# A change to a kernel

A Trainium2 kernel in Tile. Each change is traced through the code before it is run; then its result is given, and at the end why.

## The inputs

From the reference program:

~~~python
kernel_name = 'mk_recurrent_d1_jaxref_r8_f6554f'
_drawn_inputs = setup_inputs
def setup_inputs(seed: int=0):
    np.random.seed(seed)
    _w = jnp.asarray
    def _L0_attn_setup():
        import jax, jax.numpy as jnp
        import numpy as np
        B, L, D = (2, 256, 256)
        H, G, E = (16, 4, 128)
        KV = H // G
        OUT = D
        key = jax.random.key(seed)
        ks = jax.random.split(key, 12)
        s_in = 1.0 / np.sqrt(D)
        s_o = 1.0 / np.sqrt(H * E)
        return {'x': jax.random.normal(ks[0], (B, L, D), jnp.float32), 'Wq': jax.random.normal(ks[1], (D, H * E), jnp.float32) * s_in, 'bq': jnp.zeros((H * E,), jnp.float32), 'Wk': jax.random.normal(ks[2], (D, KV * E), jnp.float32) * s_in, 'bk': jnp.zeros((KV * E,), jnp.float32), 'Wv': jax.random.normal(ks[3], (D, KV * E), jnp.float32) * s_in, 'bv': jnp.zeros((KV * E,), jnp.float32), 'Wo': jax.random.normal(ks[4], (H * E, OUT), jnp.float32) * s_o, 'bo': jnp.zeros((OUT,), jnp.float32), 'gamma': jnp.ones((OUT,), jnp.float32), 'beta': jnp.zeros((OUT,), jnp.float32)}
    _L0_attn_in = _L0_attn_setup()
    def _L0_ffn_setup():
        import jax, jax.numpy as jnp
        import numpy as np
        HIDDEN = 256
        INTER = 1024
        BATCH, LOCAL_SEQ = (2, 512)
        key = jax.random.key(seed)
        k1, k2, k3 = jax.random.split(key, 3)
        h_shard = jax.random.normal(k1, (BATCH, LOCAL_SEQ, HIDDEN), dtype=jnp.float32)
        w_gate_up = jax.random.normal(k2, (2 * INTER, HIDDEN), dtype=jnp.float32) * 0.02
        w_down = jax.random.normal(k3, (HIDDEN, INTER), dtype=jnp.float32) * 0.02
        return {'h_shard': h_shard, 'w_gate_up': w_gate_up, 'w_down': w_down}
    _L0_ffn_in = _L0_ffn_setup()
    _d = {'L0_attn_x': _L0_attn_in['x'], 'L0_attn_Wq': _L0_attn_in['Wq'], 'L0_attn_bq': _L0_attn_in['bq'], 'L0_attn_Wk': _L0_attn_in['Wk'], 'L0_attn_bk': _L0_attn_in['bk'], 'L0_attn_Wv': _L0_attn_in['Wv'], 'L0_attn_bv': _L0_attn_in['bv'], 'L0_attn_Wo': _L0_attn_in['Wo'], 'L0_attn_bo': _L0_attn_in['bo'], 'L0_attn_gamma': _L0_attn_in['gamma'], 'L0_attn_beta': _L0_attn_in['beta'], 'L0_ffn_w_gate_up': _L0_ffn_in['w_gate_up'], 'L0_ffn_w_down': _L0_ffn_in['w_down']}
    _x0 = _d['L0_attn_x']
    _d['L0_attn_x'] = jax.random.normal(jax.random.fold_in(jax.random.key(seed), 1), (4, 512, 256), dtype=_x0.dtype)
    del _x0
    return _d
def setup_inputs(seed=0):
    import zlib
    import numpy as np
    out = dict(_drawn_inputs(seed))
    spreads = {'L0_attn_bq': (0.0, 0.8),
     'L0_attn_bk': (0.0, 0.8),
     'L0_attn_bv': (0.0, 0.8),
     'L0_attn_bo': (0.0, 0.8),
     'L0_attn_gamma': (1.0, 0.6),
     'L0_attn_beta': (0.0, 0.8)}
    factors = {'L0_attn_Wq': 8.0,
     'L0_attn_Wk': 8.0,
     'L0_attn_Wv': 8.0,
     'L0_attn_Wo': 8.0,
     'L0_ffn_w_gate_up': 2.798}
    for name, (base, spread) in spreads.items():
        noise = np.random.default_rng([zlib.crc32(name.encode()), seed]).standard_normal(out[name].shape)
        drawn = base * np.exp(spread * noise) if base else spread * noise
        out[name] = jnp.asarray(drawn.astype(out[name].dtype))
    for name, factor in factors.items():
        out[name] = (out[name] * factor).astype(out[name].dtype)
    return out
~~~

## The kernel

This version passes the check below.

~~~python
import math
from contextlib import ExitStack, contextmanager, nullcontext
import concourse.bass as bass
import concourse.tile as tile
from concourse import mybir
from concourse.bass import ds, ts
from concourse.masks import make_identity
from concourse._compat import with_exitstack
F32 = mybir.dt.float32
F32R = mybir.dt.float32r
AF = mybir.ActivationFunctionType
ALU = mybir.AluOpType
PSUM = bass.MemoryType.PSUM
DRAM = bass.MemoryType.DRAM
P = 128
EPS = 1e-5
S = 32
MASK = -1e9
HIGHEST = 3.4028235e38
TUNE = {'a0': 0.119, 'a1': 0.3, 's0': 0.673, 's1': 0.335, 't0': 0.293, 't1': 0.231, 'w0': 0.519, 'w1': 0.5, 'o0': -0.076, 'o1': 0.537, 'gelu_at': (0, 1), 'gelu_pos': 0.0, 'fin_g': 1, 'fin_pos': 0.616, 'gelu_behind': 'ctx', 'qd': (1, 2, 1, 0), 'l0': 0.295, 'l1': 0.095, 'l2': 0.234, 'end': {'tab': -1.229, 'T1': 0.136, 'W1': 0.362, 'T0': 0.1, 'W0': 1.019, 'Ob': 0.072, 'Obs': 0.05, 'O1': 0.6, 'O1s': 0, 'O0': 1.0199999999999998, 'key': 'ctx', 'keyb': 'pT', 'G3': 0.1, 'F3': 0.101, 'Gb': 0.5, 'Fb': 0.65, 'vec': True}}
@with_exitstack
def kernel_body(
    ctx: ExitStack,
    tc: tile.TileContext,
    x: bass.AP,
    wq: bass.AP,
    bqT: bass.AP,
    wk: bass.AP,
    bkT: bass.AP,
    wv: bass.AP,
    bvT: bass.AP,
    wo: bass.AP,
    bo: bass.AP,
    gamma: bass.AP,
    beta: bass.AP,
    wguT: bass.AP,
    wdT: bass.AP,
    out: bass.AP,
):
    nc = tc.nc
    B, L, D = x.shape
    E = bqT.shape[0]
    H = bqT.shape[1]
    KV = bkT.shape[1]
    G = H // KV
    INTER = wdT.shape[0]
    NT = L // P
    ND = D // P
    NI = INTER // P
    assert E == P and L == 512 and KV * E == 512 and G == 4 and ND == 2
    SCALE = 1.0 / math.sqrt(E)
    const = ctx.enter_context(tc.tile_pool(name="const", bufs=1))
    work = ctx.enter_context(tc.tile_pool(name="work", bufs=2))
    psum = ctx.enter_context(tc.tile_pool(name="psum", bufs=2, space=PSUM))
    dram = ctx.enter_context(tc.tile_pool(name="dram", bufs=1, space=DRAM))
    latest = {}
    @contextmanager
    def behind(*keys):
        with ExitStack() as stack:
            for k in keys:
                for ins in latest[k]:
                    stack.enter_context(tc.issue_after(ins.ins))
            yield
    def pair(tag, bufs, name, n=512):
        return work.tile([P, 2, n], F32R, tag=tag, bufs=bufs, name=name)
    def split_psum(dst, src, bias=None):
        hi, lo = dst[:, 0], dst[:, 1]
        if bias is None:
            first = nc.scalar.copy(hi, src)
            second = nc.vector.tensor_tensor(lo, src, hi.bitcast(F32), ALU.subtract)
        else:
            first = nc.scalar.activation(hi, src, AF.Identity, bias=bias)
            second = nc.vector.scalar_tensor_tensor(lo, src, bias, hi.bitcast(F32), ALU.add, ALU.subtract)
        return first, second
    def product(out_ap, lhs, rhs, first, last, **kw):
        nc.tensor.matmul(out_ap, lhs[0], rhs[0], start=first, stop=False, **kw)
        nc.tensor.matmul(out_ap, lhs[0], rhs[1], start=False, stop=False, **kw)
        nc.tensor.matmul(out_ap, lhs[1], rhs[0], start=False, stop=last, **kw)
    mhalf = const.tile([P, NT], F32, name="mhalf")
    nc.gpsimd.memset(mhalf, -0.5)
    warm = const.tile([P, 1], F32, name="warm")
    nc.scalar.activation(warm, mhalf[:, 0:1], AF.Silu)
    def split_sbuf(dst, src, hi_on, lo_on):
        if hi_on is nc.scalar:
            nc.scalar.copy(dst[0], src)
        else:
            hi_on.tensor_scalar(dst[0], src, 1.0, 1.0, ALU.mult, ALU.mult)
        lo_on.tensor_tensor(dst[1], src, dst[0].bitcast(F32), ALU.subtract)
    def load_w(name, views, hi_on=None, lo_on=None):
        st = work.tile([P, 1024], F32, tag="stage", bufs=2, name=f"st_{name}")
        at = 0
        for v in views:
            n = math.prod(v.shape[1:])
            dst = st[:, ds(at, n)]
            if len(v.shape) == 3:
                dst = dst.rearrange("p (a n) -> p a n", a=v.shape[1])
            nc.sync.dma_start(dst, v)
            at += n
        w = work.tile([P, 2, 1024], F32R, tag="w", bufs=10, name=f"w_{name}")
        n = 512
        for k in range(1024 // n):
            split_sbuf(
                (w[:, 0, ts(k, n)], w[:, 1, ts(k, n)]), st[:, ts(k, n)], hi_on or nc.gpsimd, lo_on or nc.gpsimd
            )
        return w
    p_tiles = [const.tile([P, NT, L], F32, name=f"p{k}") for k in range(2)]
    def clear(p, n):
        for t in range(NT - 1):
            nc.gpsimd.memset(p[:, t, ds(n - P + (t + 1) * S, P - (t + 1) * S)], 0.0)
    def load_x(b):
        if b < 2:
            t = work.tile([P, NT, D], F32, tag="xT", bufs=2, name=f"x_{b}")
        else:
            t = p_tiles[0][:, ts(b - 2, 2)].rearrange("p a n -> p (a n)").rearrange("p (t d) -> p t d", d=D)
        if b > 0:
            nc.sync.dma_start(t, x[b].rearrange("(t p) d -> p t d", p=P))
        return t
    gu_v = wguT.rearrange("(c p) (u f) -> c p u f", p=P, u=2)
    wd_v = wdT.rearrange("(f p) n -> p f n", p=P)
    wq_v = wq.rearrange("(c p) (r g e) -> c g p r e", p=P, r=G, g=KV)
    wo_v = wo.rearrange("(r g e) n -> g e r n", r=G, g=KV)
    xs = {0: load_x(0)}
    st_first = work.tile([P, ND, 2, 2, P], F32, tag="stage", bufs=2, name="st_gu0")
    def load_first(f):
        for c in range(ND):
            nc.sync.dma_start(st_first[:, c, :, f], gu_v[c][:, :, ts(f, P)])
    for t in range(0, NT, 2):
        for k in range(2):
            nc.sync.dma_start(xs[0][:, t + k], x[0, ts(t + k, P)])
        load_first(t // 2)
    w_first = work.tile([P, 2, 1024], F32R, tag="w", bufs=10, name="w_gu0")
    def split_first(f, lo_on=None):
        v = w_first.rearrange("p s (c u f n) -> p s c u f n", c=ND, u=2, f=2)
        for c in range(ND):
            split_sbuf((v[:, 0, c, :, f], v[:, 1, c, :, f]), st_first[:, c, :, f], nc.scalar, lo_on or nc.gpsimd)
    ident = const.tile([P, P], F32, name="ident")
    make_identity(nc, ident)
    warm_up = psum.tile([P, P], F32, tag="y0", bufs=1, name="warm_up")
    for _ in range(16):
        nc.tensor.transpose(warm_up, ident, ident)
    mv = const.tile([P, B, NT, 2], F32, name="mv")
    rstd = const.tile([P, B, NT], F32, name="rstd")
    def moments(dst, src, name):
        st = work.tile([P, nc.vector.BN_STATS_DIM], F32, tag="st", bufs=4, name=name)
        nc.vector.bn_stats(st, src)
        nc.vector.bn_aggr(dst, st)
    def inverse_root(dst, var):
        nc.vector.tensor_scalar(dst, var, EPS, 1.0, ALU.add, ALU.mult)
        nc.gpsimd.tensor_tensor(dst, dst, mhalf[:, : dst.shape[1]], ALU.pow)
    def stats(b, t0, t1):
        for t in range(t0, t1):
            moments(mv[:, b, t], xs[b][:, t], f"st_{b}_{t}")
        inverse_root(rstd[:, b, t0:t1], mv[:, b, t0:t1, 1])
    xT_dram = [dram.tile([P, ND, 2, L], F32, tag=f"xT{b}", name=f"xT_dram_{b}") for b in range(B)]
    fin_dram = [dram.tile([P, NT, 3, D], F32, tag=f"fin{b}", name=f"fin_dram_{b}") for b in range(B)]
    def normed(b, t):
        xn = work.tile([P, D], F32, tag="xn", bufs=2, name=f"xn_{b}_{t}")
        nc.vector.tensor_scalar(
            xn, xs[b][:, t], mv[:, b, t, 0:1], rstd[:, b, t : t + 1], ALU.subtract, ALU.mult
        )
        nc.sync.dma_start(fin_dram[b][:, t, 0], xn)
        return xn
    xT = {}
    def transposed(b, t):
        if t == 0:
            xT[b] = [pair("pt", 4, f"xT_{b}_{c}") for c in range(ND)]
        xn = [normed(b, t), normed(b, t + 1)]
        pt = psum.tile([P, ND, 2, P], F32, tag="t", bufs=2, name=f"pxt_{b}_{t}")
        for c in range(ND):
            for k in range(2):
                nc.tensor.transpose(pt[:, c, k], xn[k][:, ts(c, P)], ident)
        for c in range(ND):
            dst = xT[b][c][:, :, ds(t * P, 2 * P)]
            latest["xT"] = split_psum(dst, pt[:, c].rearrange("p k q -> p (k q)"))
        if t + 2 == NT:
            for c in range(ND):
                nc.sync.dma_start(xT_dram[b][:, c], xT[b][c].bitcast(F32))
    def reload(b):
        xT[b] = [pair("xT", 2, f"xT_{b}_{c}_again") for c in range(ND)]
        for c in range(ND):
            nc.sync.dma_start(xT[b][c].bitcast(F32), xT_dram[b][:, c])
    def x_pair(b, c):
        return xT[b][c][:, 0], xT[b][c][:, 1]
    stats(0, 0, 1)
    stats(0, 1, 2)
    stats(0, 2, 3)
    stats(0, 3, 4)
    transposed(0, 0)
    split_first(0)
    transposed(0, 2)
    split_first(1)
    wgu = [w_first]
    mask = const.tile([P, L], F32, name="mask")
    nc.gpsimd.memset(mask, 0.0)
    for r in range(G):
        nc.gpsimd.affine_select(
            out=mask[ts(r, S), ds(L - S, S)],
            in_=mask[ts(r, S), ds(L - S, S)],
            compare_op=ALU.is_ge,
            fill=MASK / SCALE,
            base=0,
            pattern=[[-1, S]],
            channel_multiplier=1,
        )
    for s in range(1, 4):
        with behind("xT"):
            wgu.append(
                load_w(
                    f"gu{s}",
                    [gu_v[c][:, :, ts(s, 256)] for c in range(ND)],
                    nc.scalar,
                    nc.gpsimd if s == 2 else nc.vector,
                )
            )
    for b in range(1, B):
        xs[b] = load_x(b)
    wd = [load_w(f"d{s}", [wd_v[:, ts(s, 4)]]) for s in range(2)]
    bq_sb = const.tile([P, H], F32, name="bq_sb")
    bk_sb = const.tile([P, KV], F32, name="bk_sb")
    bv_sb = const.tile([P, KV], F32, name="bv_sb")
    bo_sb = const.tile([P, D], F32, name="bo_sb")
    gb_sb = work.tile([P, 2, D], F32, tag="q0", bufs=2, name="gb_sb")
    gamma_sb, beta_sb = gb_sb[:, 0], gb_sb[:, 1]
    nc.sync.dma_start(gamma_sb, gamma.partition_broadcast(P))
    nc.sync.dma_start(beta_sb, beta.partition_broadcast(P))
    nc.sync.dma_start(bk_sb, bkT)
    nc.sync.dma_start(bq_sb, bqT)
    nc.sync.dma_start(bv_sb, bvT)
    nc.sync.dma_start(bo_sb, bo.partition_broadcast(P))
    ff_tags = [("s", 2), ("s", 2), ("t", 2), ("t", 2), ("mm", 1), ("c", 1)]
    def h_tiles(b):
        if b % 2 == 0 or b + 1 == B:
            for k in range(2 if b % 2 == 0 else 1):
                t = work.tile([P, G, 2, L], F32R, tag="q", bufs=2, name=f"hq_{b}_{k}")
                yield from (t[:, r] for r in range(G))
        else:
            yield from (pair("k", 4, f"hk_{b}_{k}") for k in range(4))
        if b % 2:
            yield from (pair("v", 5, f"hv_{b}_{k}") for k in range(4))
    n_ff = 0
    places = None
    inner = {}
    def gate_up(b, f):
        nonlocal n_ff, places
        ps = []
        w = wgu[f // 2]
        for u in range(2):
            tags = ff_tags if b + 1 < B else ff_tags[:4]
            tag, bufs = tags[n_ff % len(tags)]
            n_ff += 1
            ps.append(psum.tile([P, L], F32, tag=tag, bufs=bufs, name=f"pg_{b}_{f}_{u}"))
        parts = 2 if (b, f) == (0, 0) else 1
        n = L // parts
        for m in range(parts):
            for u in range(2):
                for c in range(ND):
                    at = c * 512 + u * 256 + (f % 2) * P
                    hi, lo = x_pair(b, c)
                    product(
                        ps[u][:, ts(m, n)],
                        (w[:, 0, ds(at, P)], w[:, 1, ds(at, P)]),
                        (hi[:, ts(m, n)], lo[:, ts(m, n)]),
                        m == 0 and c == 0,
                        c == ND - 1,
                        skip_group_check=parts > 1,
                    )
        h = work.tile([P, L], F32, tag="ctx", bufs=2, name=f"h_{b}_{f}")
        nc.scalar.activation(h, ps[0], AF.Silu)
        nc.vector.tensor_tensor(h, h, ps[1], ALU.mult)
        if f == 0:
            places = h_tiles(b)
        hT = next(places)
        nc.scalar.copy(hT[:, 0], h)
        nc.vector.tensor_tensor(hT[:, 1], h, hT[:, 0].bitcast(F32), ALU.subtract)
        inner[b, f] = hT
    def down(b, t):
        pd = psum.tile([P, D], F32, tag=f"y{t % 2}", bufs=1, name=f"pd_{b}_{t}")
        for f in range(NI):
            hT = inner[b, f][:, :, ts(t, P)]
            w = wd[f // 4][:, :, ts(f % 4, D)]
            product(pd, (hT[:, 0], hT[:, 1]), (w[:, 0], w[:, 1]), f == 0, f == NI - 1)
        g = work.tile([P, 3, D], F32, tag="gate", bufs=2, name=f"gate_{b}_{t}")
        latest.setdefault("gate", []).append(nc.scalar.activation(g[:, 0], pd, AF.Silu))
        eng = nc.gpsimd if b + 1 < B else nc.vector
        eng.tensor_tensor(g[:, 1], g[:, 0], gamma_sb, ALU.mult)
        eng.tensor_tensor(g[:, 2], g[:, 0], beta_sb, ALU.mult)
        eng.tensor_tensor(g[:, 2], g[:, 2], xs[b][:, t], ALU.add)
        nc.sync.dma_start(fin_dram[b][:, t, 1:], g[:, 1:])
    kT, vv, qT, probs, pT, ctxT = {}, {}, {}, {}, {}, {}
    wqs, wos = {}, {}
    q0, k0 = {}, {}
    banks = ["mm", "c"]
    def free_bank():
        banks.append(banks.pop(0))
        return banks[-1]
    def whole(dst, t):
        nc.gpsimd.tensor_tensor(dst, t[:, 0].bitcast(F32), t[:, 1].bitcast(F32), ALU.add)
    def keys(b, g):
        pk = psum.tile([P, L], F32, tag=free_bank(), bufs=1, name=f"pk_{b}_{g}")
        for c in range(ND):
            at = c * 512 + g * E
            product(pk, (wk_sb[:, 0, ds(at, E)], wk_sb[:, 1, ds(at, E)]), x_pair(b, c), c == 0, c == ND - 1)
        k = pair("k", 4, f"kT_{b}_{g}")
        split_psum(k, pk, bk_sb[:, g : g + 1])
        kT[b, g] = k
        k0[b, g] = work.tile([P, P], F32, tag="k0", bufs=2, name=f"k0_{b}_{g}")
        whole(k0[b, g], k[:, :, :P])
    def values(b, t):
        pv = psum.tile([P, KV * E], F32, tag=free_bank(), bufs=1, name=f"pv_{b}_{t}")
        for c in range(ND):
            xp = x_pair(b, c)
            product(
                pv,
                (xp[0][:, ts(t, P)], xp[1][:, ts(t, P)]),
                (wv_sb[:, 0, ts(c, 512)], wv_sb[:, 1, ts(c, 512)]),
                c == 0,
                c == ND - 1,
            )
        v = pair("v", 5, f"v_{b}_{t}")
        split_psum(v, pv)
        vv[b, t] = v
    def queries(b, g, r):
        h = r * KV + g
        pq = psum.tile([P, L], F32, tag=free_bank(), bufs=1, name=f"pq_{b}_{h}")
        w = wqs[g]
        for c in range(ND):
            at = c * 512 + r * E
            product(pq, (w[:, 0, ds(at, E)], w[:, 1, ds(at, E)]), x_pair(b, c), c == 0, c == ND - 1)
        if r == 0:
            qT[b, g] = work.tile([P, 2, L // S, G, S], F32R, tag="q", bufs=2, name=f"qT_{b}_{g}")
            q0[b, g] = work.tile([P, NT, G, S], F32, tag="q0", bufs=2, name=f"q0_{b}_{g}")
        q = qT[b, g][:, :, :, r]
        split_psum(q, pq.rearrange("p (t n) -> p t n", n=S), bq_sb[:, h : h + 1])
        whole(q0[b, g][:, :, r], q[:, :, :NT])
    def scores(b, g, i, t):
        n = (i + 1) * P
        seen = i * P + (t + 1) * S
        k = kT[b, g]
        if t == 0:
            if (b, g, i) in steps[-3:]:
                p = work.tile([P, NT, n], F32, tag="w", bufs=10, name=f"p_{b}_{g}_{i}")
                clear(p, n)
            else:
                p = p_tiles[steps.index((b, g, i)) % 2][:, :, L - n :]
            least = work.tile([P, NT], F32, tag="least", bufs=3, name=f"least_{b}_{g}_{i}")
            total = work.tile([P, NT], F32, tag="total", bufs=3, name=f"total_{b}_{g}_{i}")
            probs[b, g, i] = p, least, total
        p, least, total = probs[b, g, i]
        r = t
        ps = psum.tile([P, L], F32, tag="s", bufs=2, name=f"ps_{b}_{g}_{i}_{t}")
        if i == 0:
            q = q0[b, g][:, t].rearrange("p r n -> p (r n)")
            nc.tensor.matmul(ps[:, :seen], q, k0[b, g][:, :seen], start=True, stop=True)
        else:
            q = qT[b, g][:, :, i * NT + t].rearrange("p s r n -> p s (r n)")
            product(
                ps[:, :seen],
                (q[:, 0], q[:, 1]),
                (k[:, 0, :seen], k[:, 1, :seen]),
                True,
                True,
            )
        pr = p[:, t, :seen]
        nc.vector.tensor_tensor_reduce(
            pr,
            ps[:, :seen],
            mask[:, L - seen :],
            scale=-SCALE,
            scalar=HIGHEST,
            op0=ALU.add,
            op1=ALU.min,
            accum_out=least[:, r : r + 1],
        )
        with behind("gate") if (b, g, i) == (0, 0, 0) else nullcontext():
            exp = nc.scalar.activation(
                pr,
                pr,
                AF.Exp,
                bias=least[:, r : r + 1],
                scale=-1.0,
                accum_out=total[:, r : r + 1],
            )
        if r == 0:
            latest["exp"] = []
        latest["exp"].append(exp)
        if (b, g) == (B - 1, KV - 1):
            latest[f"exp{i}"] = latest["exp"]
        latest["dve"] = [nc.vector.reciprocal(total[:, r : r + 1], total[:, r : r + 1])]
        latest["pool"] = [nc.gpsimd.tensor_scalar(pr, pr, total[:, r : r + 1], 1.0, ALU.mult, ALU.mult)]
    def transposed_probs(b, g, i, j):
        p = probs[b, g, i][0]
        pt = psum.tile([P, G, NT, S], F32, tag="t", bufs=2, name=f"pt_{b}_{g}_{i}_{j}")
        for t in range(NT):
            nc.tensor.transpose(pt[:, :, t], p[:, t, ts(j, P)], ident)
        t = pair("pt", 4, f"pT_{b}_{g}_{i}_{j}")
        latest["pT"] = split_psum(t, pt.rearrange("p r t n -> p (r t n)"))[:1]
        pT[b, g, i, j] = t
    def weighted(b, g, i, j):
        if j == 0:
            tag = "mm" if (b, g, i) == steps[-1] else "c"
            ctxT[b, g, i] = psum.tile([P, G * P], F32, tag=tag, bufs=1, name=f"pc_{b}_{g}_{i}")
        pc = ctxT[b, g, i]
        t = pT.pop((b, g, i, j))
        v = vv[b, j][:, :, ts(g, E)]
        product(pc, (v[:, 0], v[:, 1]), (t[:, 0], t[:, 1]), j == 0, j == i)
        if j == i:
            c = pair("stage" if (b, g, i) == steps[-1] else "ctx", 2, f"ctxT_{b}_{g}_{i}")
            latest["ctx"] = split_psum(c, pc, bv_sb[:, g : g + 1])[:1]
            ctxT[b, g, i] = c
    acc, ys = {}, {}
    mv2 = const.tile([P, B, NT, 2], F32, name="mv2")
    def projected(b, g, i, r):
        first = g == 0 and r == 0 and i < 2
        if first:
            acc[b, i] = psum.tile([P, 2, D], F32, tag=f"y{i}", bufs=1, name=f"py_{b}_{i}")
        py = acc[b, i % 2][:, i // 2]
        c = ctxT[b, g, i]
        product(
            py,
            (c[:, 0, ts(r, P)], c[:, 1, ts(r, P)]),
            (wos[g][:, 0, ts(r, D)], wos[g][:, 1, ts(r, D)]),
            first,
            g == KV - 1 and r == G - 1,
            skip_group_check=True,
        )
        if g == KV - 1 and r == G - 1:
            if b not in ys:
                ys[b] = work.tile([P, NT, D], F32, tag="stage", bufs=2, name=f"y_{b}")
            nc.vector.tensor_tensor(ys[b][:, i], py, bo_sb, ALU.add)
    def activated(b, tiles):
        t0, t1 = min(tiles), max(tiles) + 1
        nc.scalar.activation(ys[b][:, t0:t1], ys[b][:, t0:t1], AF.Gelu)
    fin = {}
    def load_fin(b, t, tag="gate"):
        fin[b, t] = work.tile([P, 3, D], F32, tag=tag, bufs=2, name=f"fin_{b}_{t}")
        nc.sync.dma_start(fin[b, t], fin_dram[b][:, t])
    def finished(b, t, last):
        y = ys[b][:, t]
        f = fin.pop((b, t))
        (nc.vector if last else nc.gpsimd).tensor_tensor(y, y, f[:, 0], ALU.add)
        moments(mv2[:, b, t], y, f"st2_{b}_{t}")
        rs = work.tile([P, 1], F32, tag="rs2", name=f"rs2_{b}_{t}")
        inverse_root(rs, mv2[:, b, t, 1:2])
        nc.vector.scalar_tensor_tensor(y, y, mv2[:, b, t, 0:1], f[:, 1], ALU.subtract, ALU.mult)
        nc.vector.scalar_tensor_tensor(y, y, rs, f[:, 2], ALU.mult, ALU.add)
        nc.sync.dma_start(out[b].rearrange("(t p) d -> t p d", p=P)[t], y)
    for b in range(1, B):
        with behind("xT"):
            stats(b, 0, NT)
    wk_sb = load_w("k", [wk.rearrange("(c p) n -> p c n", p=P)])
    wv_sb = load_w("v", [wv.rearrange("(c p) n -> p c n", p=P)])
    def load_group(g, half=None):
        if half != 1:
            wqs[g] = load_w(f"q{g}", [wq_v[c, g] for c in range(ND)])
        if half != 0:
            wos[g] = load_w(f"o{g}", [wo_v[g]])
    load_group(0)
    steps = []
    for b in range(B):
        for g in range(KV):
            order = range(NT)
            if (b, g) == (B - 1, KV - 1):
                order = reversed(order)
            steps += [(b, g, i) for i in order]
    for b in range(B):
        for f in range(NI):
            gate_up(b, f)
            if b > 0 and f < NT:
                down(b - 1, f)
            if b + 1 < B:
                if f in (3, 5):
                    transposed(b + 1, f - 3)
                if b + 2 == B and f == NI - 1:
                    reload(0)
            elif f == 1:
                keys(0, 0)
            elif f < 2:
                pass
            elif f < 6:
                queries(0, 0, f - 2)
            elif f == 6:
                values(0, 0)
            else:
                keys(0, 1)
    for t in range(NT):
        down(B - 1, t)
    for p in p_tiles:
        clear(p, L)
    for r in range(G):
        scores(0, 0, 0, r)
        if r > 1:
            keys(0, r)
    values(0, 1)
    banks = ["mm"]
    load_group(1)
    def ahead(b, g, n):
        if g == 0 and n + 1 < NT and (b, n) != (0, 0):
            yield values, (b, n + 1)
        dist = TUNE.get("qd", (1, 1, 1, 1))
        mine = range(sum(dist[:n]), sum(dist[: n + 1]))
        if g + 1 < KV:
            for r in mine:
                yield queries, (b, g + 1, r)
        elif b + 1 < B:
            if n == 0:
                reload(b + 1)
            yield keys, (b + 1, n)
            for r in mine:
                yield queries, (b + 1, 0, r)
            if n == NT - 1:
                yield values, (b + 1, 0)
    def load_group_behind(g, half):
        with behind("pool"):
            load_group(g, half)
    def finished_behind(b, t):
        with behind("pool", "dve"):
            finished(b, t, False)
    def activated_behind(b, tiles):
        with behind(TUNE.get("gelu_behind", "ctx")):
            activated(b, tiles)
    for s, (b, g, i) in enumerate(steps[:-2]):
        n = s % NT
        chunks = []
        for m, (f, a) in enumerate(ahead(b, g, n)):
            pos = TUNE.get("a0", 0.01) + TUNE.get("a1", 0.3) * m
            chunks.append((min(pos, -1.0) if f is queries and n == NT - 1 else pos, f, a))
        for r in range(G):
            if s + 4 < len(steps):
                chunks.append((TUNE.get("s0", 0.05) + TUNE.get("s1", 0.17) * r, scores, steps[s + 1] + (r,)))
            elif s + 4 == len(steps):
                for m in range(1, 4):
                    chunks.append((TUNE.get("l0", 0.05) + TUNE.get("l1", 0.17) * r + TUNE.get("l2", 0.1) * m, scores, steps[s + m] + (r,)))
        for j in range(i + 1):
            chunks.append((TUNE.get("t0", 0.2) + TUNE.get("t1", 0.4) * j / (i + 1), transposed_probs, (b, g, i, j)))
            chunks.append((TUNE.get("w0", 0.45) + TUNE.get("w1", 0.5) * j / (i + 1), weighted, (b, g, i, j)))
        if s > 0:
            for r in range(G):
                chunks.append((TUNE.get("o0", 0.1) + TUNE.get("o1", 0.12) * r, projected, steps[s - 1] + (r,)))
        if b > 0:
            if (g, n) == TUNE.get("gelu_at", (0, NT - 1)):
                chunks.append((TUNE.get("gelu_pos", 0.0), activated_behind, (b - 1, range(NT))))
                chunks.append((0.2, load_fin, (b - 1, 0)))
            elif g == TUNE.get("fin_g", 1):
                if n + 1 < NT:
                    chunks.append((0.2, load_fin, (b - 1, n + 1)))
                chunks.append((TUNE.get("fin_pos", 0.7), finished_behind, (b - 1, n)))
        if b == 0 and g + 2 < KV and n in (1, 2):
            chunks.append((0.9, load_group_behind, (g + 2, n - 1)))
        for _, f, a in sorted(chunks, key=lambda c: c[0]):
            f(*a)
    third, before, s1, s0 = steps[-4:]
    for m, st in enumerate((third, before, s1, s0)):
        load_fin(B - 1, st[2], ("gate", "xT")[m // 2])
    def table():
        with behind(*(f"exp{i}" for i in range(NT))):
            nc.scalar.activation(warm, mhalf[:, 0:1], AF.Gelu)
    def activated_last(t, key):
        with behind(key):
            activated(B - 1, [t])
    E_ = TUNE.get("end", {})
    chunks = [(E_.get("tab", -1.0), table, ())]
    for j in range(s1[2] + 1):
        chunks.append((E_.get("T1", 0.0), transposed_probs, s1 + (j,)))
        chunks.append((E_.get("W1", 0.3), weighted, s1 + (j,)))
    for j in range(s0[2] + 1):
        chunks.append((E_.get("T0", 0.1), transposed_probs, s0 + (j,)))
        chunks.append((E_.get("W0", 0.4), weighted, s0 + (j,)))
    for r in range(G):
        chunks.append((E_.get("Ob", 0.2) + E_.get("Obs", 0.05) * r, projected, before + (r,)))
        chunks.append((E_.get("O1", 0.6) + E_.get("O1s", 0.0) * r, projected, s1 + (r,)))
        chunks.append((E_.get("O0", 0.7), projected, s0 + (r,)))
    key = E_.get("key", "exp0")
    chunks.append((E_.get("G3", 0.15), activated_last, (third[2], key)))
    chunks.append((E_.get("F3", 0.16), finished, (B - 1, third[2], False)))
    chunks.append((E_.get("Gb", 0.5), activated_last, (before[2], E_.get("keyb", "exp0"))))
    chunks.append((E_.get("Fb", 0.65), finished, (B - 1, before[2], False)))
    for _, f, a in sorted(chunks, key=lambda c: c[0]):
        f(*a)
    for _, _, t in (s1, s0):
        activated(B - 1, [t])
        finished(B - 1, t, E_.get("vec", True) or t == s0[2])
def kernel(
    L0_attn_x,
    L0_attn_Wq,
    L0_attn_bq,
    L0_attn_Wk,
    L0_attn_bk,
    L0_attn_Wv,
    L0_attn_bv,
    L0_attn_Wo,
    L0_attn_bo,
    L0_attn_gamma,
    L0_attn_beta,
    L0_ffn_w_gate_up,
    L0_ffn_w_down,
):
    import numpy as _np
    import concourse.bacc as _bacc
    from concourse.bass_utils import run_bass_kernel_spmd as _run
    given = {
        "x": L0_attn_x,
        "wq": L0_attn_Wq,
        "bqT": _np.asarray(L0_attn_bq).reshape(-1, P).T,
        "wk": L0_attn_Wk,
        "bkT": _np.asarray(L0_attn_bk).reshape(-1, P).T,
        "wv": L0_attn_Wv,
        "bvT": _np.asarray(L0_attn_bv).reshape(-1, P).T,
        "wo": L0_attn_Wo,
        "bo": L0_attn_bo,
        "gamma": L0_attn_gamma,
        "beta": L0_attn_beta,
        "wguT": _np.asarray(L0_ffn_w_gate_up).T,
        "wdT": _np.asarray(L0_ffn_w_down).T,
    }
    nc = _bacc.Bacc("TRN2", target_bir_lowering=False, num_devices=1, dynamic_dma_scratch_size=1024)
    arrays, args = {}, []
    for name, a in given.items():
        a = _np.ascontiguousarray(a)
        arrays[f"in_{name}_dram"] = a
        args.append(
            nc.dram_tensor(f"in_{name}_dram", a.shape, mybir.dt.from_np(a.dtype), kind="ExternalInput").ap()
        )
    shape = arrays["in_x_dram"].shape
    args.append(nc.dram_tensor("out_0_dram", shape, F32, kind="ExternalOutput").ap())
    with tile.TileContext(nc, schedule_with_timeline_sim=True) as tc:
        kernel_body(tc, *args)
    r = _run(nc, [arrays], core_ids=[0])
    return r.results[0]["out_0_dram"]
~~~

## The check

Each version is built for the chip and then run in the instruction-level simulator with its race detector on. The run must end, and the outputs must be finite and agree with the reference within bounds. A version can fail by a data race, a semaphore race, a deadlock, NaN or inf, wrong values, a read of memory that it has not written, or a refusal by the build. The simulator fills memory that was never written with NaN and refuses most reads of bytes that still belong to an earlier tile. Tile gives a tile its slot at its first write; tiles of one tag take their slots in the order in which the code first writes them, while other ready work may be reordered; a deadlock over slots is found when the kernel is built.

## Change 1, to the kernel above

~~~diff
--- before.py
+++ after.py
@@ -16,6 +16,7 @@
 EPS = 1e-5
 S = 32
 MASK = -1e9
+AHEAD = 3
 HIGHEST = 3.4028235e38
 TUNE = {'a0': 0.119, 'a1': 0.3, 's0': 0.673, 's1': 0.335, 't0': 0.293, 't1': 0.231, 'w0': 0.519, 'w1': 0.5, 'o0': -0.076, 'o1': 0.537, 'gelu_at': (0, 1), 'gelu_pos': 0.0, 'fin_g': 1, 'fin_pos': 0.616, 'gelu_behind': 'ctx', 'qd': (1, 2, 1, 0), 'l0': 0.295, 'l1': 0.095, 'l2': 0.234, 'end': {'tab': -1.229, 'T1': 0.136, 'W1': 0.362, 'T0': 0.1, 'W0': 1.019, 'Ob': 0.072, 'Obs': 0.05, 'O1': 0.6, 'O1s': 0, 'O0': 1.0199999999999998, 'key': 'ctx', 'keyb': 'pT', 'G3': 0.1, 'F3': 0.101, 'Gb': 0.5, 'Fb': 0.65, 'vec': True}}
 @with_exitstack
@@ -104,6 +105,7 @@
             )
         return w
     p_tiles = [const.tile([P, NT, L], F32, name=f"p{k}") for k in range(2)]
+    p_first = [const.tile([P, NT, P], F32, name=f"pf{k}") for k in range(2)]
     def clear(p, n):
         for t in range(NT - 1):
             nc.gpsimd.memset(p[:, t, ds(n - P + (t + 1) * S, P - (t + 1) * S)], 0.0)
@@ -153,6 +155,7 @@
         inverse_root(rstd[:, b, t0:t1], mv[:, b, t0:t1, 1])
     xT_dram = [dram.tile([P, ND, 2, L], F32, tag=f"xT{b}", name=f"xT_dram_{b}") for b in range(B)]
     fin_dram = [dram.tile([P, NT, 3, D], F32, tag=f"fin{b}", name=f"fin_dram_{b}") for b in range(B)]
+    w_dram = {(k, g): dram.tile([P, 2, 1024], F32, tag=f"w{k}{g}", name=f"w_dram_{k}{g}") for k in "qo" for g in range(KV)}
     def normed(b, t):
         xn = work.tile([P, D], F32, tag="xn", bufs=2, name=f"xn_{b}_{t}")
         nc.vector.tensor_scalar(
@@ -234,9 +237,9 @@
                 t = work.tile([P, G, 2, L], F32R, tag="q", bufs=2, name=f"hq_{b}_{k}")
                 yield from (t[:, r] for r in range(G))
         else:
-            yield from (pair("k", 4, f"hk_{b}_{k}") for k in range(4))
+            yield from (pair("k", 3, f"hk_{b}_{k}") for k in range(3))
         if b % 2:
-            yield from (pair("v", 5, f"hv_{b}_{k}") for k in range(4))
+            yield from (pair("v", 5, f"hv_{b}_{k}") for k in range(5))
     n_ff = 0
     places = None
     inner = {}
@@ -300,7 +303,7 @@
         for c in range(ND):
             at = c * 512 + g * E
             product(pk, (wk_sb[:, 0, ds(at, E)], wk_sb[:, 1, ds(at, E)]), x_pair(b, c), c == 0, c == ND - 1)
-        k = pair("k", 4, f"kT_{b}_{g}")
+        k = pair("k", 3, f"kT_{b}_{g}")
         split_psum(k, pk, bk_sb[:, g : g + 1])
         kT[b, g] = k
         k0[b, g] = work.tile([P, P], F32, tag="k0", bufs=2, name=f"k0_{b}_{g}")
@@ -322,7 +325,7 @@
     def queries(b, g, r):
         h = r * KV + g
         pq = psum.tile([P, L], F32, tag=free_bank(), bufs=1, name=f"pq_{b}_{h}")
-        w = wqs[g]
+        w = wqs[b * KV + g]
         for c in range(ND):
             at = c * 512 + r * E
             product(pq, (w[:, 0, ds(at, E)], w[:, 1, ds(at, E)]), x_pair(b, c), c == 0, c == ND - 1)
@@ -340,6 +343,8 @@
             if (b, g, i) in steps[-3:]:
                 p = work.tile([P, NT, n], F32, tag="w", bufs=10, name=f"p_{b}_{g}_{i}")
                 clear(p, n)
+            elif i == 0:
+                p = p_first[(b * KV + g) % 2]
             else:
                 p = p_tiles[steps.index((b, g, i)) % 2][:, :, L - n :]
             least = work.tile([P, NT], F32, tag="least", bufs=3, name=f"least_{b}_{g}_{i}")
@@ -385,9 +390,39 @@
         latest["exp"].append(exp)
         if (b, g) == (B - 1, KV - 1):
             latest[f"exp{i}"] = latest["exp"]
-        latest["dve"] = [nc.vector.reciprocal(total[:, r : r + 1], total[:, r : r + 1])]
-        latest["pool"] = [nc.gpsimd.tensor_scalar(pr, pr, total[:, r : r + 1], 1.0, ALU.mult, ALU.mult)]
+        if t == G - 1:
+            latest["dve"] = [nc.vector.reciprocal(total, total)]
+            for k in range(NT):
+                normalized(b, g, i, k)
+    def normalized(b, g, i, t):
+        p, _, total = probs[b, g, i]
+        pr = p[:, t, : i * P + (t + 1) * S]
+        latest["pool"] = [nc.gpsimd.tensor_scalar(pr, pr, total[:, t : t + 1], 1.0, ALU.mult, ALU.mult)]
+        if moved(b, g, i):
+            if t == 0:
+                turned[b, g, i] = work.tile([P, NT, i + 1, NT, S], F32, tag="w", bufs=10, name=f"pu_{b}_{g}_{i}")
+            u = turned[b, g, i]
+            nc.vector.transpose(u[:, :, :, t], p[:, t].rearrange("p (j c k) -> p c j k", c=NT, k=S))
+    def moved(b, g, i):
+        return i > 0 and (b, g, i) not in steps[-3:]
+    def exchanged(b, g, i):
+        u = turned.pop((b, g, i)).rearrange("p c j t n -> p (c j t n)")
+        n = (i + 1) * P
+        d = dram.tile([G, S, NT, n], F32, tag="pd", bufs=3, name=f"pd_{b}_{g}_{i}")
+        nc.sync.dma_start(d.rearrange("r k c n -> (r k) (c n)"), u)
+        w = work.tile([P, G, n], F32, tag="w", bufs=10, name=f"pw_{b}_{g}_{i}")
+        for c in range(NT):
+            nc.sync.dma_start(w[ts(c, S)], d[:, :, c].rearrange("r k n -> k r n"))
+        placed[b, g, i] = w
     def transposed_probs(b, g, i, j):
+        if moved(b, g, i):
+            src = placed[b, g, i][:, :, ts(j, P)]
+            t = pair("pt", 4, f"pT_{b}_{g}_{i}_{j}")
+            hi, lo = (t[:, k].rearrange("p (r n) -> p r n", r=G) for k in range(2))
+            nc.scalar.copy(hi, src)
+            (nc.gpsimd if j % 2 else nc.vector).tensor_tensor(lo, src, hi.bitcast(F32), ALU.subtract)
+            pT[b, g, i, j] = t
+            return
         p = probs[b, g, i][0]
         pt = psum.tile([P, G, NT, S], F32, tag="t", bufs=2, name=f"pt_{b}_{g}_{i}_{j}")
         for t in range(NT):
@@ -418,7 +453,7 @@
         product(
             py,
             (c[:, 0, ts(r, P)], c[:, 1, ts(r, P)]),
-            (wos[g][:, 0, ts(r, D)], wos[g][:, 1, ts(r, D)]),
+            (wos[b * KV + g][:, 0, ts(r, D)], wos[b * KV + g][:, 1, ts(r, D)]),
             first,
             g == KV - 1 and r == G - 1,
             skip_group_check=True,
@@ -449,12 +484,18 @@
             stats(b, 0, NT)
     wk_sb = load_w("k", [wk.rearrange("(c p) n -> p c n", p=P)])
     wv_sb = load_w("v", [wv.rearrange("(c p) n -> p c n", p=P)])
-    def load_group(g, half=None):
-        if half != 1:
-            wqs[g] = load_w(f"q{g}", [wq_v[c, g] for c in range(ND)])
-        if half != 0:
-            wos[g] = load_w(f"o{g}", [wo_v[g]])
-    load_group(0)
+    def load_group(kind, ph):
+        b, g = divmod(ph, KV)
+        to = wqs if kind == "q" else wos
+        if b == 0:
+            views = [wq_v[c, g] for c in range(ND)] if kind == "q" else [wo_v[g]]
+            to[ph] = load_w(f"{kind}{g}", views)
+            nc.sync.dma_start(w_dram[kind, g], to[ph].bitcast(F32))
+        else:
+            to[ph] = work.tile([P, 2, 1024], F32R, tag="w", bufs=10, name=f"w_{kind}_{b}_{g}")
+            nc.sync.dma_start(to[ph].bitcast(F32), w_dram[kind, g])
+    load_group("q", 0)
+    load_group("o", 0)
     steps = []
     for b in range(B):
         for g in range(KV):
@@ -482,36 +523,41 @@
                 values(0, 0)
             else:
                 keys(0, 1)
+    placed, turned = {}, {}
     for t in range(NT):
         down(B - 1, t)
     for p in p_tiles:
         clear(p, L)
+    for p in p_first:
+        clear(p, P)
+    load_group("q", 1)
     for r in range(G):
         scores(0, 0, 0, r)
-        if r > 1:
-            keys(0, r)
     values(0, 1)
     banks = ["mm"]
-    load_group(1)
+    for i in range(1, AHEAD):
+        for r in range(G):
+            scores(0, 0, i, r)
+            if i == AHEAD - 1 and r % 2:
+                queries(0, 1, r // 2)
+        exchanged(0, 0, i)
     def ahead(b, g, n):
         if g == 0 and n + 1 < NT and (b, n) != (0, 0):
             yield values, (b, n + 1)
-        dist = TUNE.get("qd", (1, 1, 1, 1))
-        mine = range(sum(dist[:n]), sum(dist[: n + 1]))
-        if g + 1 < KV:
-            for r in mine:
-                yield queries, (b, g + 1, r)
-        elif b + 1 < B:
-            if n == 0:
-                reload(b + 1)
-            yield keys, (b + 1, n)
-            for r in mine:
-                yield queries, (b + 1, 0, r)
-            if n == NT - 1:
-                yield values, (b + 1, 0)
-    def load_group_behind(g, half):
-        with behind("pool"):
-            load_group(g, half)
+        ph = b * KV + g
+        if n == NT - 1:
+            if ph + 2 < B * KV:
+                yield keys, divmod(ph + 2, KV)
+                for r in range(2):
+                    yield queries, (*divmod(ph + 2, KV), r)
+        if n == 0 and ph + 1 < B * KV:
+            for r in range(2, G):
+                yield queries, (*divmod(ph + 1, KV), r)
+        if g == KV - 1 and b + 1 < B and n == NT - 1:
+            yield values, (b + 1, 0)
+    def load_group_behind(kind, ph):
+        with behind("pool") if ph < KV else nullcontext():
+            load_group(kind, ph)
     def finished_behind(b, t):
         with behind("pool", "dve"):
             finished(b, t, False)
@@ -523,13 +569,13 @@
         chunks = []
         for m, (f, a) in enumerate(ahead(b, g, n)):
             pos = TUNE.get("a0", 0.01) + TUNE.get("a1", 0.3) * m
-            chunks.append((min(pos, -1.0) if f is queries and n == NT - 1 else pos, f, a))
-        for r in range(G):
-            if s + 4 < len(steps):
-                chunks.append((TUNE.get("s0", 0.05) + TUNE.get("s1", 0.17) * r, scores, steps[s + 1] + (r,)))
-            elif s + 4 == len(steps):
-                for m in range(1, 4):
-                    chunks.append((TUNE.get("l0", 0.05) + TUNE.get("l1", 0.17) * r + TUNE.get("l2", 0.1) * m, scores, steps[s + m] + (r,)))
+            chunks.append((pos, f, a))
+        if s + AHEAD < len(steps):
+            step = steps[s + AHEAD]
+            for r in range(G):
+                chunks.append((TUNE["s0"] + TUNE["s1"] * r, scores, step + (r,)))
+            if moved(*step):
+                chunks.append((1.9, exchanged, step))
         for j in range(i + 1):
             chunks.append((TUNE.get("t0", 0.2) + TUNE.get("t1", 0.4) * j / (i + 1), transposed_probs, (b, g, i, j)))
             chunks.append((TUNE.get("w0", 0.45) + TUNE.get("w1", 0.5) * j / (i + 1), weighted, (b, g, i, j)))
@@ -544,8 +590,13 @@
                 if n + 1 < NT:
                     chunks.append((0.2, load_fin, (b - 1, n + 1)))
                 chunks.append((TUNE.get("fin_pos", 0.7), finished_behind, (b - 1, n)))
-        if b == 0 and g + 2 < KV and n in (1, 2):
-            chunks.append((0.9, load_group_behind, (g + 2, n - 1)))
+        ph = b * KV + g
+        if n == 1 and ph + 1 < B * KV:
+            chunks.append((0.9, load_group_behind, ("o", ph + 1)))
+        if n == 0 and ph + 2 < B * KV:
+            chunks.append((0.9, load_group_behind, ("q", ph + 2)))
+        if n == 1 and g == KV - 2 and b + 1 < B:
+            chunks.append((0.9, reload, (b + 1,)))
         for _, f, a in sorted(chunks, key=lambda c: c[0]):
             f(*a)
     third, before, s1, s0 = steps[-4:]
~~~

### Trace

1. Hunks, in order.
 - `AHEAD = 3`: a constant.
 - `p_first`: two const tiles [128, 4, 128] F32, 2048 B per partition each.
 - `w_dram`: eight DRAM tiles [128, 2, 1024].
 - `h_tiles`: odd b takes three `k` tiles and up to five `v` tiles; tag `k` falls from 4 to 3 slots, also in `keys`.
 - `queries` and `projected` index weights by `b * KV + g`.
 - `scores`: i = 0 uses `p_first`; one reciprocal over `total` at t = 3, then `normalized` four times, for a moved step with a VectorE transpose into `turned` (tag `w`).
 - `exchanged`: a DRAM round trip through `pd` (bufs=3) into `pw` (tag `w`).
 - `transposed_probs`: a moved step splits from `placed`, without PE.
 - `load_group(kind, ph)`: from b = 1 on it reloads from `w_dram`.
 - Prologue, `ahead`, the score lookahead, group loads and `reload` are rescheduled.

2. SBUF space. `p_first` adds 2 × 2048 = 4096 B. A `k` tile is 2 × 512 × 4 = 4096 B and one slot goes. Tag `w` has an 8192 B slot; `turned` at i = 3 is 4·4·4·32·4 = 8192 B and `pw` is 4·512·4 = 8192 B. Net growth is 0.

3. FFN places. b = 1 takes three k tiles plus five v tiles, which is 8 = NI. b = 3 takes one q tile (four places), then v for f = 4..7; the generator is lazy, so the fifth is never made. v order: hv_1_0..4 fill five slots and are freed by `down(1, t)` during b = 2; then hv_3_0, 1, 2, v_0_0 (f = 6), hv_3_3 make five. `values(0, 1)` comes after `down(3, t)`, which frees hv_3. No slot cycle.

4. Does the transpose give the layout that `weighted` needs? The Trainium skill's VectorE page says its transpose works on independent 32×32 blocks, and goes SBUF to SBUF. Rows of p are (r n), from `"p s r n -> p s (r n)"`. Input columns are (j c k), viewed c j k; output is `u[:, :, :, t]`. So u[(r k), c, j, t, n] = p[(r n), t, 128j + 32c + k]. The write to `d` as `"r k c n -> (r k) (c n)"` keeps d[r, k, c, (j t n)]. `w[ts(c, S)]` takes d[:, :, c] as k r n, so partition 32c + k holds key 32c + k of tile j, with free axes r, (j t n). `ts(j, P)` picks queries t·32 + n. The old result was (r t n) with keys on partitions. They agree. The skill gives no dtype limit for this block transpose; nothing printed contradicts fp32.

5. Are all bytes read by that transpose written? It reads `p[:, t]` whole, n = 128(i+1). Exp fills :seen = 128i + 32(t+1). For `p_tiles[..][:, :, L - n :]` the remainder is the tail of physical columns 384..511, which `clear(p, L)` zeroes after `down(B-1)`; no step writes there past seen. For t = 3 there is no tail. For i = 0, `clear(p, P)` starts at 32(t+1) in `p_first`. The last three steps clear their own tile. Closed.

6. Reciprocal moved. `total` columns 0..3 are all written by `accum_out` before t = 3 ends; `normalized(k)` reads its own column. `total` and `least` are not read after the step's own scores, so three slots suffice with scores three steps ahead.

7. p reuse. Steps two apart share a `p_tiles` buffer. Moved p is last read by its transpose, earlier in the code than the next writer, and Tile orders that pair. `p_first[(ph) % 2]`: written at (ph−1, n = 1), read at (ph, 0), rewritten at (ph+1, 1). Closed.

8. Prologue and lookahead. Scores of steps 0, 1, 2 are issued first; loop s issues s + 3, ending at s = 60 for step 63. `steps[:-2]` runs to s = 61, so every step is scored once. `scores(0,1,0)` at s = 1 needs four query heads: r = 0, 1 from the prologue, r = 2, 3 from `ahead` at s = 0. Middle trip: (ph, 3) makes keys and queries 0, 1 for ph+2; (ph+1, 0) makes 2, 3; scores (ph+2, 0) come at (ph+1, 1). At the end ph+2 < 16 stops. `placed` and `turned` exist before the first moved step.

9. Slots k, q, q0, k0. At (ph, 3) `keys(ph+2)` is written; kT[ph] was last read by scores (ph, 3) at (ph, 0), so three slots suffice. qT[ph+2] replaces qT[ph], likewise finished. q0[0,1] needs gb_sb's slot, whose last reader is in `down(3, t)`, before the prologue queries. k0[ph] is finished after scores (ph, 0). No cycle.

10. Tag `w`, ten slots. The first ten are 4 gate-up, 2 down, wk, wv, q0, o0. q1 follows `down(3)`, with seven slots releasable. After the prologue wk, wv, o0, q1, pw1, pw2 are live. Steady state, at (ph, 0): wq[ph+1] ends with the queries; wq[ph+2] comes at 0.9 beside wk, wv, wo[ph−1], wo[ph], pw1, pw2: seven. `turned` at 1.678 comes after wo[ph−1]'s last use at 1.535; adding pw at 1.9 gives at most eight. At n = 1, wo[ph+1] is added: wk, wv, one q, two o, two pw. At n = 2 turned and pw join, staying at nine or below. pw(s) is last read at 0.466 of step s. The last three p tiles come when wk and wv are finished. No allocation needs a later release.

11. Weights. `w_dram[kind, g]` is stored when ph < 4, for q 0, 1, 2, 3 and o 0..3, and read from ph = 4 on; Tile tracks the DRAM tile. o(ph+1) loads at (ph, 1); its first `projected` is at (ph+1, 1). The bytes were already rounded F32R. Stage: all `load_w` finish at (0, 2, 1), before `ys[0]` at (0, 3, 1).

12. xT. Last reads of xT[b]: `values(b, 3)` at (b, 0, 2), keys at (b, 1, 3), queries 2, 3 at (b, 2, 0). `reload(b+1)` is at (b, 2, 1), the first use at (b, 2, 3). `values(b+1, 0)` at (b, 3, 3) takes the fifth v slot.

13. DRAM exchange. The Trainium skill's DMA page warns that a DMA reading an earlier DMA's writes needs a semaphore wait. Here both go through the tile `d`, so Tile records write-then-read and emits the wait. The four loads write disjoint partition ranges and dim 0 alone steps partitions; the permutation sits on the DRAM side.

14. Tail. A moved step leaves `latest["pT"]` alone, but s0 and s1 are not moved and set it at 0.1–0.37, before `Gb` at 0.5. `exp0`..`exp3` are set by scores of (3, 3, ·). GpSimd's `lo` reads SBUF only. Closed.

15. Weighing. No fault was met. The riskiest new access is the transpose plus DRAM exchange feeding `weighted`; `w[ts(c, S)]` from `"r k n -> k r n"` closes its layout, and Tile's tracking of `d` its order. The residual risk is the builder's rules on the 4-D fp32 transpose operands. The forecast is a pass.

Verdict before the run: it passes the check (chance of passing: 82 in 100).

### Result

The version passed the check. It also gave the right result on a Trainium2 chip.

## Why change 1 passed

A near version deadlocked:

~~~text
DeadlockException: Deadlock detected!
Tile hk_1_3_698 (needed by I-699, InstTensorCopy from kernel.py::276) is waiting for a slot of tag 'xT' of pool 'work' (bufs=2); all of that tag's slots are held by hk_1_1_596, x_1_225.
Tile pd_1_2_966 (needed by I-967, InstMatmult from kernel.py::77) is waiting for a slot of tag 'y0' of pool 'psum' (bufs=1); all of that tag's slots are held by pd_1_0_866.
Tile pd_1_3_1016 (needed by I-1017, InstMatmult from kernel.py::77) is waiting for a slot of tag 'y1' of pool 'psum' (bufs=1); all of that tag's slots are held by pd_1_1_916.
[cut]
~~~

From that version to this one:

~~~diff
--- before.py
+++ after.py
@@ -238,7 +238,7 @@
                 yield from (t[:, r] for r in range(G))
         else:
-            yield from (pair(("k","xT")[k%2], (3,2)[k%2], f"hk_{b}_{k}") for k in range(4))
+            yield from (pair("k", 3, f"hk_{b}_{k}") for k in range(3))
         if b % 2:
-            yield from (pair("v", 5, f"hv_{b}_{k}") for k in range(4))
+            yield from (pair("v", 5, f"hv_{b}_{k}") for k in range(5))
     n_ff = 0
     places = None
~~~

The easiest place to break was where `h_tiles` puts the eight FFN activations of b = 1. `down(1, t)` sums over every f, so each `inner[1, f]` must have a slot before any `down(1, t)` can finish. Here `pair("k", 3, ...)` gives three and `pair("v", 5, ...)` gives five, which is NI = 8, with nothing else holding those slots during b = 1.

The near version took four from `("k","xT")[k%2]` and four from `v`. Tag `xT` has two slots, first used by `x_0` and `x_1`. `x_0` is released after `down(0, t)`, and hk_1_1 then holds its slot. `x_1` stays, because `down` reads `xs[b][:, t]`. So hk_1_3 needs a slot that only `down(1, t)` frees, and `down(1, t)` needs hk_1_3. The message names exactly those holders, hk_1_1_596 and x_1_225. The pd_1_2 and pd_1_3 waits on `y0` and `y1` are the same cycle seen later: pd_1_0 and pd_1_1 cannot finish.

The rule, from the code and the message: a tile's slot must not depend on a reader that needs that tile. The other new path, `transpose` and `exchanged`, keeps its layout through `w[ts(c, S)]` and its order through the tile `d`.

The trace in hindsight. The forecast was right. Step 3 decided the place the near version got wrong: three `k` plus five `v` places make 8 = NI, and the `v` order recounts correctly.

Step 14 is false in "set it at 0.1–0.37": T0 is 0.1 and T1 is 0.136, with no spread over j. Both still precede Gb at 0.5.

Step 7 is false as worded in "Steps two apart share a `p_tiles` buffer": step 4 has i = 0 and uses `p_first`, so step 2's buffer is next used by step 6. Its conclusion stands.

Step 1 is too broad in at least two places. "odd b takes three `k` tiles" holds for b = 1 only, since b = 3 is the last batch and takes a `q` tile, as step 3 says. "i = 0 uses `p_first`" leaves out the last step, (3, 3, 0), which is in `steps[-3:]` and takes a tile of tag `w`, as step 5 says.

Step 15 ranked the transpose and exchange as riskiest and left open the fp32 transpose operands of step 4. The build and the chip run settle that doubt.

To carry over. When activations are parked in slots of other tags, count per tag the slots that long-lived tiles still hold. Check that no parked tile still has to wait for a slot whose holder is released only by the reader that waits for all the parked tiles.
